# A change to a kernel

A Trainium2 kernel in raw Bass. Each change is traced through the code before it is run; then its result is given, and at the end why.

## The inputs

The reference program's inputs, by name, type and shape:

~~~text
x: float32 [2, 256, 128]
ctx_1024: float32 [2, 512, 128]
mask_BxS2_ff1: float32 [2, 512]
mask_SxS2_bk0: bool [256, 512]
mask_BxS2_ik1: int32 [2, 512]
L0_xattn_w_q: float32 [16, 128, 64]
L0_xattn_w_k: float32 [16, 128, 64]
L0_xattn_w_v: float32 [16, 128, 64]
L0_xattn_w_o: float32 [1024, 128]
L0_xattn_b_o: float32 [128]
L0_ffn_tile_sigs: float32 [8, 128]
L0_ffn_W: float32 [8, 128, 128]
L0_ffn_b: float32 [8, 128]
L1_xattn_Wq: float32 [128, 128]
L1_xattn_Wk: float32 [128, 128]
L1_xattn_Wv: float32 [128, 128]
L1_xattn_Wo: float32 [128, 128]
L1_ffn_Wq: float32 [128, 128]
L1_ffn_bq: float32 [128]
L1_ffn_Wk: float32 [128, 128]
L1_ffn_bk: float32 [128]
L1_ffn_Wv: float32 [128, 128]
L1_ffn_bv: float32 [128]
L1_ffn_Wo: float32 [128, 128]
L1_ffn_bo: float32 [128]
L1_ffn_ln1_g: float32 [128]
L1_ffn_ln1_b: float32 [128]
L1_ffn_ln2_g: float32 [128]
L1_ffn_ln2_b: float32 [128]
L1_ffn_gate_w: float32 [128, 8]
L1_ffn_gate_b: float32 [8]
L1_ffn_W1: float32 [8, 128, 512]
L1_ffn_b1: float32 [8, 512]
L1_ffn_W2: float32 [8, 512, 128]
L1_ffn_b2: float32 [8, 128]
L2_xattn_ln_gamma: float32 [128]
L2_xattn_ln_beta: float32 [128]
L2_xattn_w_q: float32 [128, 1024]
L2_xattn_w_kv: float32 [128, 2048]
L2_xattn_w_out: float32 [1024, 128]
L2_xattn_b_out: float32 [128]
L2_xattn_gate: float32 [1]
L2_ffn_weight: float32 [128, 128]
L2_ffn_bias: float32 [128]
L2_ffn_delta_w: float32 [128, 4]
L2_ffn_delta_act: float32 [1]
L3_xattn_Wq: float32 [128, 128]
L3_xattn_bq: float32 [128]
L3_xattn_Wk: float32 [128, 128]
L3_xattn_bk: float32 [128]
L3_xattn_Wv: float32 [128, 128]
L3_xattn_bv: float32 [128]
L3_ffn_attention_mask: float32 [4, 1, 512, 512]
L3_ffn_position_ids: int32 [4, 512]
L3_ffn_router_w: float32 [128, 1]
L3_ffn_router_b: float32 [1]
L3_ffn_wq: float32 [128, 128]
L3_ffn_wk: float32 [128, 128]
L3_ffn_wv: float32 [128, 128]
L3_ffn_wo: float32 [128, 128]
L3_ffn_w1: float32 [128, 512]
L3_ffn_w2: float32 [512, 128]
L3_ffn_ln1: float32 [128]
L3_ffn_ln2: float32 [128]
~~~

## The kernel

This version passes the check below. Parts that the changes do not touch are left out, as marked.

~~~python
from contextlib import ExitStack
import concourse.bass as bass
from concourse import mybir
F32 = mybir.dt.float32
F16 = mybir.dt.float16
BF16 = mybir.dt.bfloat16
I32 = mybir.dt.int32
U8 = mybir.dt.uint8
ALU = mybir.AluOpType
ACT = mybir.ActivationFunctionType
AX = mybir.AxisListType
P = 128
B, S, D = 2, 256, 128
SK = 512
NT = B * S // P
# ... lines 16 to 18 left out
H = 16
DH = 64
DN = 8
INNER = H * DH
NPAIR = INNER // P
E = 8
# ... lines 25 to 29 left out
BIG = 3.0e38
PARTS = ((0, 0), (1, 0), (0, 1))
# ... lines 32 to 37 stand in the diff
UPH = B * 2
UPI = HPI * UPH
# ... lines 40 to 70 left out
def build(nc, A, out, upto=8):
    with ExitStack() as ctx:
        def sb(name, shape, dt=F32):
            return ctx.enter_context(nc.sbuf_tensor(name, shape, dt))
        named = {}
        def sem(name):
            if name not in named:
                named[name] = ctx.enter_context(nc.semaphore(name.replace(".", "_")))
            return named[name]
        bank = {b: ctx.enter_context(nc.psum_tensor(f"ps{b}", [P, 512], F32))
                for b in ["S0", "S1", "S2", "S3", "T0", "T1", "O", "M"]}
        full = {b: sem(f"full_{b}") for b in bank}
# ... lines 83 to 85 left out
        def take(pe, name, b, times=1):
            at[name] = (b, fills[b])
            if fills[b]:
                pe.wait_ge(free[b], fills[b])
            fills[b] += times
            return bank[b]
        def filled(eng, name, n=0):
            b, k = at[name]
            eng.wait_ge(full[b], k + 1 + n)
            return bank[b]
        def emptied(eng, name, n=0):
            b, k = at[name]
            eng.wait_ge(free[b], k + 1 + n)
        def full_of(name):
            return full[at[name][0]]
        def free_of(name):
            return free[at[name][0]]
        X = sb("X", [P, NT, D])
        ident = sb("ident", [P, P])
# ... lines 105 to 112 left out
        before = sb("before", [P, E, E])
# ... lines 114 to 116 left out
        Amat = sb("Amat", [P, H, D])
        V = sb("V", [P, NC, INNER])
        O = sb("Oall", [P, NT, INNER])
# ... lines 120 to 124 left out
        HT = [O[:, 2 * k:2 * k + 2, :].rearrange("p a c -> p (a c)").rearrange("p (k t) -> p k t", k=NF)
              for k in range(2)]
# ... lines 127 to 135 stand in the diff
        PT = [sb(f"PT{k}", [P, SK]) for k in range(4)]
        PTH = [PT[k][:].bitcast(F16)[:, 0:SK] for k in range(4)]
# ... lines 138 to 154 left out
        XN = [sb(f"XN{k}", [P, NT, D]) for k in range(2)]
        XT = [sb(f"XT{k}", [P, TOK]) for k in range(2)]
        tmp = sb("tmp", [P, NT, D])
# ... lines 158 to 182 left out
        l3wo = sb("l3wo", [P, D])
        l3w1 = sb("l3w1", [P, F])
# ... lines 185 to 191 stand in the diff
        slot_f = sb("slot_f", [P, SLOTS])
        pick = sb("pick", [P, NT, GS])
# ... lines 194 to 219 stand in the diff
        h3 = sb("h3", [P, NF, GS])
        keep = sb("keep", [P, NT])
# ... lines 222 to 230 left out
        route_w = Amat[:, 0:E, :]
        OTN = PT[0][:]
        wrow = PT[0][:].rearrange("p (t j) -> p t j", t=NT)
# ... lines 234 to 241 stand in the diff
        rowp = {n: rows[:, ROW_AT[n], :] for n, _ in ROWS}
        colp = {n: cols[:, E * NF + k:E * NF + k + 1] for k, n in enumerate(COLS)}
# ... lines 244 to 249 left out
        def wide(t):
            return t.unsqueeze(1).broadcast_to([P, NT, D])
# ... lines 252 to 280 left out
        def pe_wide_values(pe, L, parts, banks="S0 S1 S2 S3"):
# ... lines 282 to 284 left out
            for n in parts:
                b = names[n % len(names)]
                ps = take(pe, f"{L}.V{n}", b)
                c, half = n // 2, n % 2
                pe.matmul(ps[:], ctxT[:, c * P:(c + 1) * P], bigw[:, 2, half * 512:(half + 1) * 512],
                          start=True, stop=True).then_inc(full[b], 1)
        def pe_attention(pe, a, KT, xT, last_v):
# ... lines 292 to 303 left out
            def reuse(name, k):
                b, base = at[name]
# ... lines 306 to 419 left out
            pe_tiles(pe, f"{name}.b", "O", lambda t: ohT[:, t * P:(t + 1) * P], lambda t: rows8[:], D)
# ... lines 421 to 428 left out
        def pe_l0f(pe):
# ... lines 430 to 440 left out
            for n in range(2 * NT):
                ps = take(pe, f"L0f.y{n}", f"S{n % 4}")
                half, t = n // NT, n % NT
# ... lines 444 to 463 left out
        def pe_l1f(pe):
# ... lines 465 to 484 left out
            def hidden(i, k2):
                par = k2 % 2
                pe.wait_ge(sem(f"ld.W1_{par}"), 16 * (i + k2 // 2 + 1))
                for k in range(NF):
                    b, base = at[f"moe.h{k}"]
                    pe.wait_ge(free[b], base + 2 * i + k2)
                    pe.matmul(bank[b][:], W1[par][:, k * P:(k + 1) * P], XT[0][:], start=True, stop=True)\
                        .then_inc(full[b], 1)
            def outputs(i, k2):
                b, base = at[f"moe.y{k2}"]
                pe.wait_ge(sem(f"ld.W2_{k2}"), 16 * (i + 1))
                pe.wait_ge(free[b], base + i)
# ... lines 497 to 502 left out
            def rounds(i, last):
                for k2 in range(2):
# ... lines 505 to 510 stand in the diff
                rounds(i, False)
            rounds(E // 2 - 1, True)
        def pe_l2x(pe):
            pe_wide_values(pe, "L2", range(6, 2 * NC))
            pe_ln(pe, "L2x", XN[1])
# ... lines 516 to 519 left out
        def pe_l2f(pe):
# ... lines 521 to 524 left out
            pe.transpose(ps[:, 0:P], sq[:, 9, :], ident[:]).then_inc(full["T0"], 1)
# ... lines 526 to 529 left out
        def pe_l3x(pe):
            pe_ln(pe, "L3x", XN[1])
            emptied(pe, "L3x.xt")
            pe_one(pe, "L3x.q", "M", sq[:, 10, :], XT[1][:])
            pe_attention(pe, L3X, KN, XT[1], ["L3x.v0", "L3x.v1"])
        def pe_l3f(pe):
# ... lines 536 to 543 stand in the diff
            pe_one(pe, "L3f.w", "M", rw_all[:], XT[0][:])
# ... lines 545 to 556 stand in the diff
                for q2 in range(2):
                    t2 = 2 * b + q2
                    for q1 in range(2):
# ... lines 560 to 570 stand in the diff
            pe.wait_ge(sem("ld.L3f"), 6 * 16)
# ... lines 572 to 577 stand in the diff
                mm = pe.transpose(ps[:, k * GS:(k + 1) * GS], ra[:, k * H:(k + 1) * H, :].rearrange("p h d -> p (h d)"),
# ... lines 579 to 605 stand in the diff
            pe.wait_ge(sem("L3f.hn"), 2)
            turned("L3f.x1T", hn[:])
            emptied(pe, "L3f.x1T")
            ps = take(pe, "L3f.h", "O")
            for k in range(NF):
                mm = pe.matmul(ps[:, k * GS:(k + 1) * GS], l3w1[:, k * P:(k + 1) * P], hnT[:], start=True, stop=True)
            mm.then_inc(full["O"], 1)
            emptied(pe, "L3f.h")
            ps = take(pe, "L3f.y", "O")
            for k in range(NF):
                mm = pe.matmul(ps[0:GS, 0:D], h3[:, k, :], l3w2[:, k, :], start=(k == 0), stop=(k == NF - 1))
            mm.then_inc(full["O"], 1)
# ... lines 618 to 620 left out
        def _(pe):
            pe.wait_ge(sem("ident"), 2)
# ... lines 623 to 652 left out
        def act_copy(act, name, dst, n=512):
            ps = filled(act, name)
            nc.scalar.copy(dst, ps[:, 0:n]).then_inc(free_of(name), 1)
        def act_high(act, name, dst, bias=None, scale=1.0):
            ps = filled(act, name)
            src = ps[:] if len(dst.shape) == 2 else ps[:].rearrange("p (k d) -> p k d", d=dst.shape[-1])
            if bias is None:
                ins = nc.scalar.mul(dst, src, scale)
            else:
                ins = nc.scalar.activation(dst, src, ACT.Identity, bias=bias)
# ... lines 663 to 676 left out
        def act_attention(act, a, last_mask=None):
# ... lines 678 to 686 left out
            def exps(i, j):
# ... lines 688 to 691 left out
                if not isinstance(i, int) or i * UPI + j >= 4:
                    b, base = at[f"{n}.T{j % 2}"]
# ... lines 694 to 701 left out
            def proj(h, hh):
                filled(act, f"{n}.proj", h)
                if not isinstance(h, int) or h >= 2:
                    b, base = at[f"{n}.S3"]
# ... lines 706 to 728 left out
        def act_moe(act):
# ... lines 730 to 732 left out
            def gelus(i, k2):
                for k in range(NF):
# ... lines 735 to 737 left out
                    nc.scalar.activation(HT[k2][:, k, :], ps[:], ACT.Gelu,
                                         bias=cols[:, bass.ds((2 * i + k2) * NF + k, 1)]).then_inc(free_of(f"moe.h{k}"), 1)
# ... lines 740 to 745 left out
        def _(act):
# ... lines 747 to 758 left out
            if upto >= 3:
                act_copy(act, "L1x.xt", XT[0][:])
                act_high(act, "L1x.q", q16[:, 0:TOK], scale=float(DN) ** -0.5)
# ... lines 762 to 764 left out
            if upto >= 4:
# ... lines 766 to 769 left out
                act_wide_prep(act, "L2")
# ... lines 771 to 776 stand in the diff
                act_copy(act, "L2x.xt", XT[1][:])
# ... lines 778 to 786 left out
            if upto >= 7:
                act_copy(act, "L3x.xt", XT[1][:])
# ... lines 789 to 798 stand in the diff
                    .then_inc(free_of("L3f.h"), 1)
        @block.vector
        def _(dve):
            chain = [0]
            def link(ins):
                chain[0] += 1
                ins.then_inc(sem("dve_chain"), 1)
                dve.wait_ge(sem("dve_chain"), chain[0])
            def ln(name, src, dst, meanwhile=()):
                for t in range(NT):
                    ins = dve.bn_stats(ln_st[:, t, :], src[:, t, :])
                link(ins)
                for t in range(NT):
                    ins = dve.bn_aggr(ln_mv[:, t, :], ln_st[:, t, :])
# ... lines 813 to 817 left out
                for t in range(NT):
                    dve.tensor_scalar(dst[:, t, :], src[:, t, :], ln_mv[:, t, 0:1], ln_rs[:, t:t + 1],
                                      ALU.subtract, ALU.mult).then_inc(sem(f"{name}.xn"), 1)
            def copy(name, dst, n=512):
                ps = filled(dve, name)
                dve.tensor_copy(dst, ps[:, 0:n]).then_inc(free_of(name), 1)
            def low(name, dst, high, bias=None, scale=None):
# ... lines 825 to 827 left out
                if bias is not None:
                    ins = dve.scalar_tensor_tensor(out=dst, in0=src, scalar=bias, in1=high, op0=ALU.add,
                                                   op1=ALU.subtract)
                elif scale is not None:
                    ins = dve.scalar_tensor_tensor(out=dst, in0=src, scalar=scale, in1=high, op0=ALU.mult,
                                                   op1=ALU.subtract)
                else:
                    ins = dve.tensor_tensor(dst, src, high, ALU.subtract)
                ins.then_inc(free_of(name), 1)
# ... lines 837 to 839 left out
            def wide_prep(L):
# ... lines 841 to 843 left out
                for g in range(1, 4, 2):
                    ps = filled(dve, f"{L}.A{g}")
                    dve.tensor_copy(Amat[:, heads(g), :], ps[:].rearrange("p (c d) -> p c d", c=4))\
                        .then_inc(free_of(f"{L}.A{g}"), 1)
# ... lines 848 to 852 left out
            def mask_prep():
                dve.wait_ge(sem("ld.mask_in"), 16)
                for q in range(2):
                    ins = dve.tensor_copy(tmp32[q], mask_in[:, q, :])
                link(ins)
                for q in range(2):
                    dve.tensor_reduce(any_key[:, q:q + 1], tmp32[q], AX.X, ALU.max)
                    ins = dve.tensor_scalar(mask_n[:, q, :], tmp32[q], 0.0, -1.0e9, ALU.is_equal, ALU.mult)
# ... lines 861 to 863 left out
            def attention(a, bias=None):
# ... lines 865 to 917 left out
                def norm(i, hh):
# ... lines 919 to 922 left out
                    dve.tensor_tensor(O[:, :, bass.ds(col, a.dv)],
                                      ps[:, 0:UPH * a.dv].rearrange("p (t v) -> p t v", t=UPH),
                                      rZ[:, hh % 2, :].unsqueeze(2).broadcast_to([P, UPH, a.dv]), ALU.mult)\
                        .then_inc(free["O"], 1)
# ... lines 927 to 962 left out
            def out_copies(a, chunks):
                for c in range(1, chunks, 2):
                    copy(f"{a.name}.oT{c}", OT[:, c, :])
            def add_out(name, bias):
                ps = filled(dve, name)
                link(dve.tensor_tensor(tmp[:], ps[:].rearrange("p (t d) -> p t d", t=NT), wide(bias), ALU.add))
                link(dve.tensor_tensor(X[:], X[:], tmp[:], ALU.add))
                dve.tensor_copy(small[:, 63:64], small[:, 62:63]).then_inc(free_of(name), 1)
            def choose(src, count):
# ... lines 972 to 982 stand in the diff
                    low(f"L1x.k{g}", KN[:, CTX + g * 512:CTX + (g + 1) * 512], KN[:, g * 512:(g + 1) * 512])
                else:
                    low(f"L1x.v{g}", VNL[:, 4 * g:4 * g + 4, :], VNH[:, 4 * g:4 * g + 4, :])
            def l0f():
                ln("L0f", X, XN[1], [lambda: l1x_low(0, "k"), lambda: l1x_low(1, "k")])
                for g in range(2):
                    l1x_low(g, "v")
                copy("vec", cols[:], NV)
                copy("L0f.sigT", signT[:], E)
# ... lines 992 to 994 left out
                dve.tensor_copy(small[:, 0:1], small[:, 62:63]).then_inc(sem("L0f.factors"), 1)
                done = [0] * NT
                for half in range(2):
                    for k in range(4):
                        for t in range(NT):
# ... lines 1000 to 1006 left out
                            ins = dve.scalar_tensor_tensor(out=X[:, t, :], in0=bank[f"S{t}"][:, k * P:(k + 1) * P],
                                                           scalar=oh8[:, t, 4 * half + k:4 * half + k + 1],
                                                           in1=X[:, t, :], op0=ALU.mult, op1=ALU.add)
                            if k < 3:
                                chain[0] += 1
                                done[t] = chain[0]
                                ins.then_inc(sem("dve_chain"), 1)
                            else:
                                ins.then_inc(free_of(f"L0f.y{n}"), 1)
# ... lines 1016 to 1019 left out
                dve.tensor_tensor(X[:], X[:], ps[:].rearrange("p (t d) -> p t d", t=NT), ALU.add)\
                    .then_inc(free_of("L0f.b"), 1)
                emptied(dve, "L0f.b")
            def copy_rows(name):
                ps = filled(dve, name)
                dve.tensor_copy(ohT[:], ps[0:E, :]).then_inc(free_of(name), 1)
            def l1x():
                ln("L1x", X, XN[0])
                low("L1x.q", q16[:, TOK:2 * TOK], q16[:, 0:TOK], scale=float(DN) ** -0.5)
                dve.tensor_copy(small[:, 0:1], small[:, 62:63]).then_inc(sem("L1x.keys"), 1)
# ... lines 1030 to 1032 left out
                dve.tensor_copy(small[:, 63:64], small[:, 62:63]).then_inc(free_of("L1x.y"), 1)
# ... lines 1034 to 1039 left out
            def l1f():
# ... lines 1041 to 1046 left out
                halves(q16[:, 0:TOK], q16[:, TOK:2 * TOK], Zt[:]).then_inc(free_of("L1f.q"), 1)
                low("L1f.k", KN[:, CTX:CTX + TOK], KN[:, 0:TOK], bias=colp["L1_ffn_bk"])
                ps = filled(dve, "L1f.v")
                link(dve.tensor_tensor(tmp[:], ps[:].rearrange("p (t d) -> p t d", t=NT),
                                       wide(rowp["L1_ffn_bv"]), ALU.add))
                halves(VNH[:, 0:NT, :], VNL[:, 0:NT, :], tmp[:]).then_inc(free_of("L1f.v"), 1)
                dve.tensor_copy(small[:, 0:1], small[:, 62:63]).then_inc(sem("L1f.keys"), 1)
                attention(L1F)
                ps = filled(dve, "L1f.y")
                dve.tensor_tensor(y_sb[:], ps[:].rearrange("p (t d) -> p t d", t=NT), wide(rowp["L1_ffn_bo"]),
                                  ALU.add).then_inc(free_of("L1f.y"), 1)
                emptied(dve, "L1f.y")
# ... lines 1059 to 1064 stand in the diff
                                  shortp["L1_ffn_gate_b"].unsqueeze(1).broadcast_to([P, NT, E]), ALU.add)\
                    .then_inc(free_of("L1f.gate"), 1)
                emptied(dve, "L1f.gate")
                link(dve.tensor_reduce(rank[:], sc8[:], AX.X, ALU.max))
                dve.tensor_tensor(sc8[:], sc8[:], rank[:].unsqueeze(2).broadcast_to([P, NT, E]), ALU.subtract)\
# ... lines 1070 to 1073 left out
                link(dve.tensor_reduce(rank[:], pr8[:], AX.X, ALU.add))
                link(dve.reciprocal(cnt[:], rank[:]))
                link(dve.tensor_tensor(pr8[:], pr8[:], cnt[:].unsqueeze(2).broadcast_to([P, NT, E]), ALU.mult))
                choose(pr8, 2)
                dve.tensor_tensor(oh8[:], oh8[:], pr8[:], ALU.mult).then_inc(sem("moe.factors"), 1)
                copy_rows("moe.cT")
                ps = filled(dve, "moe.b")
                dve.tensor_copy(acc[:], ps[:].rearrange("p (t d) -> p t d", t=NT)).then_inc(free_of("moe.b"), 1)
                emptied(dve, "moe.b")
                def add_up(i, k2):
# ... lines 1084 to 1088 left out
                    for t in range(NT):
                        ins = dve.scalar_tensor_tensor(out=acc[:, t, :], in0=ps[:, t * P:(t + 1) * P],
# ... lines 1091 to 1096 stand in the diff
                    add_up(i, 0)
                    add_up(i, 1)
# ... lines 1099 to 1101 left out
                link(scaled_add(acc, acc, "L1_ffn_ln2_g", "L1_ffn_ln2_b", XN[0]))
                link(dve.tensor_tensor(X[:], X[:], acc[:], ALU.add))
            def l2x():
                ln("L2a", X, y_sb, lows("L2", range(8, 10)))
# ... lines 1106 to 1108 left out
                scaled_add(XN[1], y_sb, "L2_xattn_ln_gamma", "L2_xattn_ln_beta", None).then_inc(sem("L2x.xn"), NT)
# ... lines 1110 to 1121 left out
                dve.tensor_copy(small[:, 63:64], small[:, 62:63]).then_inc(free_of("L2x.y"), 1)
# ... lines 1123 to 1127 left out
            def l3x_v(g):
# ... lines 1129 to 1132 left out
                halves(VNH[:, 4 * g:4 * g + 4, :], VNL[:, 4 * g:4 * g + 4, :], part[:])\
                    .then_inc(free_of(f"L3x.v{g}"), 1)
# ... lines 1135 to 1159 left out
            def l2f():
# ... lines 1161 to 1169 left out
                quantise(y_sb[:].rearrange("p t d -> p (t d)"), acc[:].rearrange("p t d -> p (t d)"), NT * NQ,
                         dlt[:, 4:5].broadcast_to([P, NT * NQ])).then_inc(sem("L2f.xn"), NT)
# ... lines 1172 to 1174 left out
            def l3x():
# ... lines 1176 to 1178 left out
                halves(Qst[0][:, 0:TOK], Qst[0][:, TOK:2 * TOK], Zt[:]).then_inc(free_of("L3x.q"), 1)
                emptied(dve, "L3x.q")
                dve.tensor_copy(small[:, 0:1], small[:, 62:63]).then_inc(sem("L3x.qst"), 1)
                dve.tensor_copy(small[:, 1:2], small[:, 62:63]).then_inc(sem("L3x.keys"), 1)
                attention(L3X, lambda j: row_b[:, (j // 2) * SK:(j // 2 + 1) * SK])
                emptied(dve, "L3x.O")
                link(dve.tensor_tensor(X[:], X[:], O[:, :, 0:D], ALU.add))
            def rms(src, gain, k):
                link(dve.tensor_tensor(hn[:], src, src, ALU.mult))
                link(dve.tensor_reduce(ss[:, 0:1], hn[:], AX.X, ALU.add))
                dve.tensor_scalar(ss[:, 1:2], ss[:, 0:1], 1.0 / D, 1e-6, ALU.mult, ALU.add)\
                    .then_inc(sem("L3f.ms"), 1)
# ... lines 1191 to 1204 stand in the diff
                emptied(dve, "L3f.w")
                link(dve.tensor_tensor(cmp1[:, :, 0:P], wrow, ident[:].unsqueeze(1).broadcast_to([P, NT, P]),
                                       ALU.mult))
                link(dve.tensor_reduce(wcol[:], cmp1[:, :, 0:P], AX.X, ALU.add))
                dve.tensor_copy(xw[:, :, D], wcol[:])
                dve.wait_ge(sem("consts"), 5)
                for t in range(NT):
# ... lines 1212 to 1225 stand in the diff
                                            ALU.is_equal)
# ... lines 1227 to 1306 stand in the diff
                dve.tensor_copy(o3T[:], ps[:, 0:GS]).then_inc(free_of("L3f.oT"), 1)
                ps = filled(dve, "L3f.o2")
                dve.tensor_tensor(x1[:], ps[0:GS, 0:D], xs[:, 0:D], ALU.add).then_inc(free_of("L3f.o2"), 1)
# ... lines 1310 to 1312 left out
                dve.tensor_copy(hnT[:], ps[:, 0:GS]).then_inc(free_of("L3f.x1T"), 1)
                ps = filled(dve, "L3f.y")
# ... lines 1315 to 1327 stand in the diff
            copy("ctxT1", ctxT[:, 512:1024])
            emptied(dve, "ctxT0")
# ... lines 1330 to 1355 left out
            dve.tensor_copy(small[:, 61:62], small[:, 62:63]).then_inc(sem("done"), 1)
        @block.gpsimd
        def _(pool):
# ... lines 1359 to 1361 left out
            def stage_A(a, L):
# ... lines 1363 to 1365 left out
                for h in range(2):
                    pool.tensor_copy(Ast[h][:], Amat[:, h, :]).then_inc(sem(f"{n}.ast"), 1)
# ... lines 1368 to 1399 left out
            pool.memset(ident[:], 0.0).then_inc(sem("ident"), 1)
            pool.wait_ge(sem("ident"), 1)
            pool.affine_select(out=ident[:], in_=ident[:], compare_op=ALU.not_equal, fill=1.0, base=0,
                               pattern=[[-1, P]], channel_multiplier=1).then_inc(sem("ident"), 1)
            pool.wait_ge(sem("half"), 1)
# ... lines 1405 to 1418 stand in the diff
            pool.iota(slot_i[:], [[1, SLOTS]], base=0, channel_multiplier=0).then_inc(sem("pconst"), 1)
            pool.wait_ge(sem("pconst"), 3)
            pool.tensor_copy(slot_f[:], slot_i[:]).then_inc(sem("pconst"), 1)
            pool.wait_ge(sem("pconst"), 4)
            pool.memset(slot_f[:, NSEL:SLOTS], -1.0).then_inc(sem("consts"), 1)
            pool.wait_ge(sem("consts"), 5)
            pool.memset(one[:], 1.0).then_inc(sem("consts"), 1)
            pool.memset(s_half[:], -0.5).then_inc(sem("pconst"), 1)
            pool.wait_ge(sem("pconst"), 5)
            pool.wait_ge(sem("consts"), 6)
# ... lines 1429 to 1453 left out
        def _(sp):
            tiles = "b (t p) d -> p (b t) d"
            sp.dma_start(X[:], A["x"].rearrange(tiles, p=P)).then_inc(sem("ld.x"), 16)
# ... lines 1457 to 1564 left out
~~~

## The check

Each version is built for the chip and then run in the instruction-level simulator with its race detector on. The run must end, and the outputs must be finite and agree with the reference within bounds. A version can fail by a data race, a semaphore race, a deadlock, NaN or inf, wrong values, a read of memory that it has not written, or a refusal by the build. The simulator fills memory that was never written with NaN and refuses most reads of bytes that still belong to an earlier tile.

## Change 1, to the kernel above

~~~diff
--- before.py
+++ after.py
@@ -32,6 +32,7 @@
 SLOTS = 32
 NSEL = int(0.125 * S) - 1
 GS = B * SLOTS
+NXW = D + 1 + DN
 PI = 3.141592653589793
 LN2 = 0.6931471805599453
 HPI = 2
@@ -127,9 +128,9 @@
         cmp1 = O[:, 0, :].rearrange("p (t j) -> p t j", t=NT)
         cmp2 = O[:, 1, :].rearrange("p (t j) -> p t j", t=NT)
         qm = O[:, 2, :].rearrange("p (h k) -> p h k", h=H)
-        s3 = O[0:GS, 3, :].rearrange("p (h k) -> p h k", h=H)
-        p3 = Amat[0:GS, 0:8, :].rearrange("p a c -> p (a c)").rearrange("p (h k) -> p h k", h=H)
-        p3T = Amat[0:GS, 8:16, :].rearrange("p a c -> p (a c)").rearrange("p (h k) -> p h k", h=H)
+        s3 = O[:, 3, 0:H * GS // 2].rearrange("p (k j) -> p k j", j=GS)
+        p3 = Amat[:, 0:4, :].rearrange("p a c -> p (a c)").rearrange("p (k j) -> p k j", j=GS)
+        p3T = Amat[0:GS, 8:16, :]
         Ast = [sb(f"Ast{k}", [P, D]) for k in range(2)]
         Qst = [sb(f"Qst{k}", [P, 2 * TOK], F16) for k in range(2)]
         Pb = [sb(f"Pb{k}", [P, SK]) for k in range(4)]
@@ -185,7 +186,7 @@
         l3w2 = sb("l3w2", [P, NF, D])
         rw_all = sb("rw_all", [P, P])
         wcol = sb("wcol", [P, NT])
-        earlier = sb("earlier", [P, 2, S])
+        later = sb("later", [P, 2, S])
         rank = sb("rank", [P, NT])
         cnt = sb("cnt", [P, NT])
         slot_i = sb("slot_i", [P, SLOTS], I32)
@@ -194,26 +195,28 @@
         amask = sb("amask", [P, NT, S])
         pos_i = sb("pos_i", [NT, P], I32)
         pos_f = sb("pos_f", [NT, P])
-        xw = sb("xw", [P, NT, D + 2])
-        G = sb("G", [P, NT, GS])
-        block_m = sb("block_m", [GS, GS])
-        sel_m = sb("sel_m", [GS, GS])
-        xs = sb("xs", [GS, D + 2])
+        xw = sb("xw", [P, NT, NXW])
+        G = sb("G", [P, NT, 2, GS])
+        block_m = sb("block_m", [P, GS])
+        sel_m = sb("sel_m", [P, GS])
+        par = sb("par", [P, 2])
+        twice = sb("twice", [P, GS])
+        xs = sb("xs", [GS, NXW])
         ss = sb("ss", [GS, 4])
         s_half = sb("s_half", [GS, 1])
         hn = sb("hn", [GS, D])
         hnT = sb("hnT", [P, GS])
         qkv = sb("qkv", [GS, 3, D])
-        inv = sb("inv", [GS, 4])
-        ang = sb("ang", [GS, 8])
-        ang2 = sb("ang2", [GS, 8])
-        trig = sb("trig", [GS, 8])
-        cosb = sb("cosb", [GS, 8])
-        sinb = sb("sinb", [GS, 8])
+        inv = sb("inv", [P, 4])
+        pos_p = sb("pos_p", [P, NT])
+        ang = sb("ang", [P, NT, 8])
+        ang2 = sb("ang2", [P, NT, 8])
         ra = sb("ra", [GS, 2 * H, DN])
         rb = sb("rb", [GS, 2 * H, DN])
         qkT = sb("qkT", [P, 2, GS])
-        mx3 = sb("mx3", [GS, H])
+        mx3 = sb("mx3", [P, H // 2])
+        rz3 = sb("rz3", [P, H // 2, 2])
+        o3p = sb("o3p", [P, D])
         o3 = sb("o3", [GS, D])
         o3T = sb("o3T", [P, GS])
         x1 = sb("x1", [GS, D])
@@ -234,8 +237,8 @@
         pickT = PT[1][0:GS, :]
         sc8 = sb("sc8", [P, NT, E])
         pr8 = sb("pr8", [P, NT, E])
-        g88 = sb("g88", [P, NT, E, E])
-        h88 = sb("h88", [P, NT, E, E])
+        g88 = tmp[:, 0:2, :].rearrange("p a (t e j) -> p (a t) e j", e=E, j=E)
+        h88 = tmp[:, 2:4, :].rearrange("p a (t e j) -> p (a t) e j", e=E, j=E)
         rk8 = sb("rk8", [P, NT, E])
         oh8 = sb("oh8", [P, NT, E])
         small = sb("small", [P, 64])
@@ -505,6 +508,9 @@
                     if not (last and k2 == 1):
                         hidden(i, k2 + 1)
                     outputs(i, k2)
+            pe.wait_ge(sem("L3f.posf"), 1)
+            ps = take(pe, "L3f.pos", "O")
+            pe.transpose(ps[:, 0:NT], pos_f[:], ident[0:NT, 0:NT]).then_inc(full["O"], 1)
             hidden(0, 0)
             pe_onehot_rows(pe, "moe", b2w)
             with pe.Fori(0, E // 2 - 1) as i:
@@ -536,8 +542,6 @@
             def turned(name, src, b="O", parts=GS):
                 ps = take(pe, name, b)
                 pe.transpose(ps[:, 0:parts], src, ident[0:parts, 0:parts]).then_inc(full[b], 1)
-            pe.wait_ge(sem("L3f.posf"), 1)
-            turned("L3f.pos", pos_f[:], "O", NT)
             pe_ln(pe, "L3f", XN[0])
             emptied(pe, "L3f.xt")
             pe.wait_ge(sem("L3f.rw"), 1)
@@ -545,12 +549,8 @@
             pe.wait_ge(sem("L3f.pick"), 1)
             ps = take(pe, "L3f.xs", "S3")
             for t in range(NT):
-                mm = pe.matmul(ps[0:GS, 0:D + 2], pick[:, t, :], xw[:, t, :], start=(t == 0), stop=(t == NT - 1))
+                mm = pe.matmul(ps[0:GS, 0:NXW], pick[:, t, :], xw[:, t, :], start=(t == 0), stop=(t == NT - 1))
             mm.then_inc(full["S3"], 1)
-            ps = take(pe, "L3f.pT", "S0")
-            for t in range(NT):
-                mm = pe.transpose(ps[0:GS, t * P:(t + 1) * P], pick[:, t, :], ident[:])
-            mm.then_inc(full["S0"], 1)
             pe.wait_ge(sem("ld.amask"), 2 * 16)
             ps = take(pe, "L3f.g", "S1")
             for b in range(B):
@@ -560,11 +560,6 @@
                         mm = pe.matmul(ps[:, t2 * GS:(t2 + 1) * GS], amask[:, 2 * b + q1, q2 * P:(q2 + 1) * P],
                                        pick[:, 2 * b + q1, :], start=(q1 == 0), stop=(q1 == 1))
             mm.then_inc(full["S1"], 1)
-            emptied(pe, "L3f.g")
-            ps = take(pe, "L3f.m", "S2")
-            for t in range(NT):
-                mm = pe.matmul(ps[0:GS, 0:GS], G[:, t, :], pick[:, t, :], start=(t == 0), stop=(t == NT - 1))
-            mm.then_inc(full["S2"], 1)
             pe.wait_ge(sem("L3f.hn"), 1)
             turned("L3f.hT", hn[:])
             emptied(pe, "L3f.hT")
@@ -572,6 +567,16 @@
             ps = take(pe, "L3f.qkv", "O")
             pe.matmul(ps[0:GS, 0:3 * D], hnT[:], l3w[:].rearrange("p k d -> p (k d)"), start=True, stop=True)\
                 .then_inc(full["O"], 1)
+            ps = take(pe, "L3f.pT", "S0")
+            for t in range(NT):
+                mm = pe.transpose(ps[0:GS, t * P:(t + 1) * P], pick[:, t, :], ident[:])
+            mm.then_inc(full["S0"], 1)
+            emptied(pe, "L3f.g")
+            ps = take(pe, "L3f.m", "S2")
+            for t in range(NT):
+                mm = pe.matmul(ps[:, 0:GS], G[:, t, :, :].rearrange("p r s -> p (r s)"), pick[:, t, :],
+                               start=(t == 0), stop=(t == NT - 1))
+            mm.then_inc(full["S2"], 1)
             pe.wait_ge(sem("L3f.rope"), 1)
             ps = take(pe, "L3f.qkT", "O")
             for k in range(2):
@@ -579,27 +584,27 @@
                                   ident[0:GS, 0:GS])
             mm.then_inc(full["O"], 1)
             pe.wait_ge(sem("L3f.qm"), 1)
-            for g in range(2):
-                ps = take(pe, f"L3f.s{g}", f"S{g}")
-                for k in range(8):
-                    mm = pe.matmul(ps[0:GS, k * GS:(k + 1) * GS], qm[:, 8 * g + k, :], qkT[:, 1, :],
-                                   start=True, stop=True)
-                mm.then_inc(full[f"S{g}"], 1)
+            ps = take(pe, "L3f.s", "S0")
+            for k in range(H // 2):
+                mm = pe.matmul(ps[:, k * GS:(k + 1) * GS], qm[:, 2 * k:2 * k + 2, :].rearrange("p r s -> p (r s)"),
+                               qkT[:, 1, :], start=True, stop=True)
+            mm.then_inc(full["S0"], 1)
             pe.wait_ge(sem("L3f.exp"), 1)
             for g in range(2):
                 ps = take(pe, f"L3f.pt{g}", f"S{2 + g}")
-                for k in range(8):
-                    mm = pe.transpose(ps[0:GS, k * GS:(k + 1) * GS], p3[:, 8 * g + k, :], ident[0:GS, 0:GS])
+                for k in range(4):
+                    mm = pe.transpose(ps[0:GS, k * P:(k + 1) * P], p3[:, 4 * g + k, :], ident[:])
                 mm.then_inc(full[f"S{2 + g}"], 1)
             for g in range(2):
                 emptied(pe, f"L3f.pt{g}")
             ps = take(pe, "L3f.o", "O")
-            for h in range(H):
-                mm = pe.matmul(ps[0:GS, h * DN:(h + 1) * DN], p3T[:, h, :], qkv[:, 2, h * DN:(h + 1) * DN],
+            for k in range(H // 2):
+                mm = pe.matmul(ps[:, k * 2 * DN:(k + 1) * 2 * DN], p3T[:, k, :], qkv[:, 2, k * 2 * DN:(k + 1) * 2 * DN],
                                start=True, stop=True)
             mm.then_inc(full["O"], 1)
             pe.wait_ge(sem("L3f.o3"), 1)
-            turned("L3f.oT", o3[:])
+            ps = take(pe, "L3f.oT", "O")
+            pe.matmul(ps[:, 0:GS], o3p[:], twice[:], start=True, stop=True).then_inc(full["O"], 1)
             emptied(pe, "L3f.oT")
             ps = take(pe, "L3f.o2", "O")
             pe.matmul(ps[0:GS, 0:D], o3T[:], l3wo[:], start=True, stop=True).then_inc(full["O"], 1)
@@ -771,6 +776,8 @@
                 act_copy(act, "L1g.xt", XT[0][:])
                 act_moe(act)
                 act_wide_values(act, "L2", range(6, 2 * NC))
+                act.wait_ge(sem("L3f.angle"), 1)
+                nc.scalar.activation(xw[:, :, D + 1:NXW], ang[:], ACT.Sin).then_inc(sem("L3f.trig"), 1)
             if upto >= 5:
                 act.wait_ge(sem("ld.short"), 16 * len(SHORT))
                 nc.scalar.activation(tanh_g[:], shortp["L2_xattn_gate"], ACT.Tanh).then_inc(sem("L2x.tanh"), 1)
@@ -789,10 +796,8 @@
                 act_attention(act, L3X)
             if upto >= 8:
                 act_copy(act, "L3f.xt", XT[0][:])
-                act.wait_ge(sem("L3f.angle"), 1)
-                nc.scalar.activation(trig[:], ang[:], ACT.Sin).then_inc(sem("L3f.trig"), 1)
                 act.wait_ge(sem("L3f.s3"), 1)
-                nc.scalar.activation(p3.rearrange("p h k -> p (h k)"), s3.rearrange("p h k -> p (h k)"),
+                nc.scalar.activation(p3.rearrange("p k j -> p (k j)"), s3.rearrange("p k j -> p (k j)"),
                                      ACT.Exp).then_inc(sem("L3f.exp"), 1)
                 ps = filled(act, "L3f.h")
                 nc.scalar.activation(h3[:].rearrange("p k s -> p (k s)"), ps[:, 0:NF * GS], ACT.Gelu_apprx_tanh)\
@@ -972,11 +977,11 @@
                 dve.wait_ge(sem("consts2"), 1)
                 e_ = src[:].unsqueeze(3).broadcast_to([P, NT, E, E])
                 j_ = src[:].unsqueeze(2).broadcast_to([P, NT, E, E])
-                dve.tensor_tensor(g88[:], j_, e_, ALU.is_gt)
-                link(dve.tensor_tensor(h88[:], j_, e_, ALU.is_equal))
-                link(dve.tensor_tensor(h88[:], h88[:], before[:].unsqueeze(1).broadcast_to([P, NT, E, E]), ALU.mult))
-                link(dve.tensor_tensor(g88[:], g88[:], h88[:], ALU.add))
-                link(dve.tensor_reduce(rk8[:], g88[:], AX.X, ALU.add))
+                dve.tensor_tensor(g88, j_, e_, ALU.is_gt)
+                link(dve.tensor_tensor(h88, j_, e_, ALU.is_equal))
+                link(dve.tensor_tensor(h88, h88, before[:].unsqueeze(1).broadcast_to([P, NT, E, E]), ALU.mult))
+                link(dve.tensor_tensor(g88, g88, h88, ALU.add))
+                link(dve.tensor_reduce(rk8[:], g88, AX.X, ALU.add))
                 link(dve.tensor_scalar(oh8[:], rk8[:], count - 0.5, None, ALU.is_lt))
             def l1x_low(g, k):
                 if k == "k":
@@ -1059,6 +1064,7 @@
                 ln("L1fn", y_sb, y_sb)
                 dve.wait_ge(sem("L1fn.xn"), NT)
                 scaled_add(XN[0], y_sb, "L1_ffn_ln1_g", "L1_ffn_ln1_b", XN[1]).then_inc(sem("L1g.xn"), NT)
+                l3_positions()
                 ps = filled(dve, "L1f.gate")
                 dve.wait_ge(sem("ld.short"), 16 * len(SHORT))
                 dve.tensor_tensor(sc8[:], ps[:, 0:NT * E].rearrange("p (t e) -> p t e", e=E),
@@ -1091,6 +1097,7 @@
                                                        scalar=oh8[:, t, bass.ds(2 * i + k2, 1)], in1=acc[:, t, :],
                                                        op0=ALU.mult, op1=ALU.add)
                     ins.then_inc(free_of(f"moe.y{k2}"), 1)
+                l3_angles()
                 add_up(0, 0)
                 add_up(0, 1)
                 with dve.Fori(1, E // 2) as i:
@@ -1191,14 +1198,46 @@
                 dve.wait_ge(sem("L3f.rms"), k)
                 dve.scalar_tensor_tensor(out=hn[:], in0=src, scalar=ss[:, 2:3], in1=rowp[gain][0:GS, :],
                                          op0=ALU.mult, op1=ALU.mult).then_inc(sem("L3f.hn"), 1)
-            def l3f():
+            def l3_constants():
+                dve.memset(pick[:], 0.0)
+                dve.memset(par[:], 0.0)
+                link(dve.memset(block_m[:], -1.0e30))
+                for r in range(2):
+                    dve.memset(par[r * GS:(r + 1) * GS, r:r + 1], 1.0)
+                    for b in range(B):
+                        p0 = r * GS + b * SLOTS
+                        ins = dve.memset(block_m[p0:p0 + SLOTS, b * SLOTS:b * SLOTS + NSEL], 0.0)
+                for k in range(4):
+                    ins = dve.memset(inv[:, k:k + 1], 10000.0 ** (-k / 4.0))
+                link(ins)
+            def l3_positions():
                 dve.wait_ge(sem("ld.pos"), 2 * 16)
                 dve.tensor_copy(pos_f[:], pos_i[:]).then_inc(sem("L3f.posf"), 1)
                 dve.tensor_copy(rw_all[:], colp["L3_ffn_router_w"].broadcast_to([P, P])).then_inc(sem("L3f.rw"), 1)
+                dve.tensor_tensor(twice[:], ident[:, 0:GS], ident[:, GS:2 * GS], ALU.add).then_inc(sem("L3f.twice"), 1)
+            def l3_angles():
+                copy("L3f.pos", pos_p[:], NT)
+                emptied(dve, "L3f.pos")
+                a0, a1 = ang[:, :, 0:4], ang[:, :, 4:8]
+                b0, b1 = ang2[:, :, 0:4], ang2[:, :, 4:8]
+                link(dve.tensor_tensor(a0, inv[:].unsqueeze(1).broadcast_to([P, NT, 4]),
+                                       pos_p[:].unsqueeze(2).broadcast_to([P, NT, 4]), ALU.mult))
+                link(dve.tensor_scalar(b0, a0, 1.0 / (2 * PI), None, ALU.mult))
+                link(dve.tensor_scalar(b0, b0, 1.5 * 2.0 ** 23, None, ALU.add))
+                link(dve.tensor_scalar(b0, b0, 1.5 * 2.0 ** 23, None, ALU.subtract))
+                link(dve.scalar_tensor_tensor(out=a0, in0=b0, scalar=-6.28125, in1=a0, op0=ALU.mult, op1=ALU.add))
+                link(dve.scalar_tensor_tensor(out=a0, in0=b0, scalar=-(2 * PI - 6.28125), in1=a0, op0=ALU.mult,
+                                              op1=ALU.add))
+                link(dve.tensor_scalar(a1, a0, PI / 2, None, ALU.add))
+                link(dve.tensor_scalar(b1, a1, PI, -2 * PI, ALU.is_gt, ALU.mult))
+                link(dve.tensor_tensor(a1, a1, b1, ALU.add))
+                dve.tensor_scalar(ang[:], ang[:], -3.1415925, 3.1415925, ALU.max, ALU.min)\
+                    .then_inc(sem("L3f.angle"), 1)
+            def l3f():
                 ln("L3f", X, XN[0])
                 dve.wait_ge(sem("L3f.xn"), NT)
                 dve.tensor_copy(xw[:, :, 0:D], XN[0][:])
-                copy("L3f.pos", xw[:, :, D + 1], NT)
+                dve.wait_ge(sem("L3f.trig"), 1)
                 ps = filled(dve, "L3f.w")
                 dve.tensor_scalar(wrow.rearrange("p t j -> p (t j)"), ps[:], shortp["L3_ffn_router_b"], None,
                                   ALU.add).then_inc(free_of("L3f.w"), 1)
@@ -1212,14 +1251,13 @@
                     b, q = t // 2, t % 2
                     batch = wrow[:, 2 * b:2 * b + 2, :].rearrange("p t j -> p (t j)")
                     dve.tensor_scalar(cmp2[:, t, :], batch, wcol[:, t:t + 1], None, ALU.is_ge)
-                    link(dve.scalar_tensor_tensor(out=cmp1[:, t, :], in0=batch, scalar=wcol[:, t:t + 1],
-                                                  in1=earlier[:, q, :], op0=ALU.is_equal, op1=ALU.mult))
-                    link(dve.scalar_tensor_tensor(out=cmp1[:, t, :], in0=batch, scalar=wcol[:, t:t + 1],
-                                                  in1=cmp1[:, t, :], op0=ALU.is_gt, op1=ALU.add))
-                dve.tensor_reduce(rank[:], cmp1, AX.X, ALU.add)
-                link(dve.tensor_reduce(cnt[:], cmp2, AX.X, ALU.add))
+                    ins = dve.scalar_tensor_tensor(out=cmp1[:, t, :], in0=batch, scalar=wcol[:, t:t + 1],
+                                                   in1=later[:, q, :], op0=ALU.is_equal, op1=ALU.mult)
+                link(ins)
+                dve.tensor_reduce(cnt[:], cmp2, AX.X, ALU.add)
+                link(dve.tensor_reduce(rank[:], cmp1, AX.X, ALU.add))
                 dve.tensor_scalar(keep[:], cnt[:], NSEL + 0.5, None, ALU.is_gt)
-                link(dve.memset(pick[:], 0.0))
+                link(dve.tensor_tensor(rank[:], cnt[:], rank[:], ALU.subtract))
                 for t in range(NT):
                     b = t // 2
                     ins = dve.tensor_scalar(pick[:, t, b * SLOTS:(b + 1) * SLOTS], slot_f[:], rank[:, t:t + 1], None,
@@ -1227,80 +1265,64 @@
                 link(ins)
                 dve.tensor_copy(small[:, 0:1], small[:, 62:63]).then_inc(sem("L3f.pick"), 1)
                 ps = filled(dve, "L3f.xs")
-                dve.tensor_copy(xs[:], ps[0:GS, 0:D + 2]).then_inc(free_of("L3f.xs"), 1)
+                dve.tensor_copy(xs[:], ps[0:GS, 0:NXW]).then_inc(free_of("L3f.xs"), 1)
                 emptied(dve, "L3f.xs")
                 rms(xs[:, 0:D], "L3_ffn_ln1", 1)
-                ps = filled(dve, "L3f.pT")
-                dve.tensor_copy(pickT, ps[0:GS, :]).then_inc(free_of("L3f.pT"), 1)
                 ps = filled(dve, "L3f.g")
-                dve.tensor_copy(G[:].rearrange("p t s -> p (t s)"), ps[:, 0:NT * GS]).then_inc(free_of("L3f.g"), 1)
-                pos = xs[:, D + 1:D + 2]
-                for k in range(4):
-                    dve.memset(inv[:, k:k + 1], 10000.0 ** (-k / 4.0))
-                link(dve.memset(small[:, 2:3], 0.0))
-                link(dve.tensor_scalar(ang[:, 0:4], inv[:], pos, None, ALU.mult))
-                link(dve.tensor_scalar(ang2[:, 0:4], ang[:, 0:4], 1.0 / (2 * PI), None, ALU.mult))
-                link(dve.tensor_scalar(ang2[:, 0:4], ang2[:, 0:4], 1.5 * 2.0 ** 23, None, ALU.add))
-                link(dve.tensor_scalar(ang2[:, 0:4], ang2[:, 0:4], 1.5 * 2.0 ** 23, None, ALU.subtract))
-                link(dve.scalar_tensor_tensor(out=ang[:, 0:4], in0=ang2[:, 0:4], scalar=-6.28125, in1=ang[:, 0:4],
-                                              op0=ALU.mult, op1=ALU.add))
-                link(dve.scalar_tensor_tensor(out=ang[:, 0:4], in0=ang2[:, 0:4], scalar=-(2 * PI - 6.28125),
-                                              in1=ang[:, 0:4], op0=ALU.mult, op1=ALU.add))
-                link(dve.tensor_scalar(ang[:, 4:8], ang[:, 0:4], PI / 2, None, ALU.add))
-                link(dve.tensor_scalar(ang2[:, 4:8], ang[:, 4:8], PI, -2 * PI, ALU.is_gt, ALU.mult))
-                link(dve.tensor_tensor(ang[:, 4:8], ang[:, 4:8], ang2[:, 4:8], ALU.add))
-                dve.tensor_scalar(ang[:], ang[:], -3.1415925, 3.1415925, ALU.max, ALU.min)\
-                    .then_inc(sem("L3f.angle"), 1)
+                dve.tensor_copy(G[:], ps[:, 0:NT * GS].rearrange("p (t s) -> p t s", t=NT).unsqueeze(2)
+                                .broadcast_to([P, NT, 2, GS])).then_inc(free_of("L3f.g"), 1)
                 ps = filled(dve, "L3f.hT")
                 dve.tensor_copy(hnT[:], ps[:, 0:GS]).then_inc(free_of("L3f.hT"), 1)
-                dve.wait_ge(sem("L3f.trig"), 1)
-                dve.tensor_copy(cosb[:, 0:4], trig[:, 4:8])
-                dve.tensor_copy(cosb[:, 4:8], trig[:, 4:8])
-                dve.tensor_scalar(sinb[:, 0:4], trig[:, 0:4], -1.0, None, ALU.mult)
-                link(dve.tensor_copy(sinb[:, 4:8], trig[:, 0:4]))
+                for t in range(NT):
+                    ins = dve.scalar_tensor_tensor(out=X[:, t, :], in0=XN[0][:, t, :], scalar=keep[:, t:t + 1],
+                                                   in1=X[:, t, :], op0=ALU.mult, op1=ALU.add)
+                link(ins)
                 ps = filled(dve, "L3f.qkv")
                 dve.tensor_copy(qkv[:].rearrange("p k d -> p (k d)"), ps[0:GS, 0:3 * D]).then_inc(free_of("L3f.qkv"), 1)
                 emptied(dve, "L3f.qkv")
                 qk = qkv[:, 0:2, :].rearrange("p k (h d) -> p (k h) d", d=DN)
-                dve.tensor_tensor(ra[:], qk, cosb[:].unsqueeze(1).broadcast_to([GS, 2 * H, DN]), ALU.mult)
-                dve.tensor_tensor(rb[:, :, 0:4], qk[:, :, 4:8], sinb[:, 0:4].unsqueeze(1).broadcast_to([GS, 2 * H, 4]),
-                                  ALU.mult)
-                link(dve.tensor_tensor(rb[:, :, 4:8], qk[:, :, 0:4],
-                                       sinb[:, 4:8].unsqueeze(1).broadcast_to([GS, 2 * H, 4]), ALU.mult))
-                dve.tensor_tensor(ra[:], ra[:], rb[:], ALU.add).then_inc(sem("L3f.rope"), 1)
-                link(dve.memset(block_m[:], -1.0e30))
-                for b in range(B):
-                    ins = dve.memset(block_m[b * SLOTS:(b + 1) * SLOTS, b * SLOTS:b * SLOTS + NSEL], 0.0)
-                link(ins)
+                half = [GS, 2 * H, DN // 2]
+                sin = xs[:, D + 1:D + 5].unsqueeze(1).broadcast_to(half)
+                cos = xs[:, D + 5:D + 9].unsqueeze(1).broadcast_to(half)
+                dve.tensor_tensor(ra[:, :, 0:4], qk[:, :, 0:4], cos, ALU.mult)
+                dve.tensor_tensor(ra[:, :, 4:8], qk[:, :, 4:8], cos, ALU.mult)
+                dve.tensor_tensor(rb[:, :, 0:4], qk[:, :, 4:8], sin, ALU.mult)
+                link(dve.tensor_tensor(rb[:, :, 4:8], qk[:, :, 0:4], sin, ALU.mult))
+                dve.tensor_tensor(ra[:, :, 0:4], ra[:, :, 0:4], rb[:, :, 0:4], ALU.subtract)
+                dve.tensor_tensor(ra[:, :, 4:8], ra[:, :, 4:8], rb[:, :, 4:8], ALU.add).then_inc(sem("L3f.rope"), 1)
+                ps = filled(dve, "L3f.pT")
+                dve.tensor_copy(pickT, ps[0:GS, :]).then_inc(free_of("L3f.pT"), 1)
                 ps = filled(dve, "L3f.m")
-                dve.tensor_tensor(sel_m[:], ps[0:GS, 0:GS], block_m[:], ALU.add).then_inc(free_of("L3f.m"), 1)
+                dve.tensor_tensor(sel_m[:], ps[:, 0:GS], block_m[:], ALU.add).then_inc(free_of("L3f.m"), 1)
                 ps = filled(dve, "L3f.qkT")
                 dve.tensor_copy(qkT[:].rearrange("p k s -> p (k s)"), ps[:, 0:2 * GS]).then_inc(free_of("L3f.qkT"), 1)
                 emptied(dve, "L3f.qkT")
                 dve.tensor_tensor(qm, qkT[:, 0, :].unsqueeze(1).broadcast_to([P, H, GS]),
                                   heads_of[:].unsqueeze(2).broadcast_to([P, H, GS]), ALU.mult).then_inc(sem("L3f.qm"), 1)
                 emptied(dve, "L3f.m")
-                for g in range(2):
-                    ps = filled(dve, f"L3f.s{g}")
-                    dve.tensor_tensor(s3[:, 8 * g:8 * g + 8, :], ps[0:GS, :].rearrange("p (h k) -> p h k", h=8),
-                                      sel_m[:].unsqueeze(1).broadcast_to([GS, 8, GS]), ALU.add)\
-                        .then_inc(free_of(f"L3f.s{g}"), 1)
-                for g in range(2):
-                    emptied(dve, f"L3f.s{g}")
+                pairs = [P, H // 2, GS]
+                ps = filled(dve, "L3f.s")
+                dve.tensor_tensor(s3, ps[:].rearrange("p (k j) -> p k j", j=GS), sel_m[:].unsqueeze(1).broadcast_to(pairs),
+                                  ALU.add).then_inc(free_of("L3f.s"), 1)
+                emptied(dve, "L3f.s")
                 link(dve.tensor_reduce(mx3[:], s3, AX.X, ALU.max))
-                dve.tensor_tensor(s3, s3, mx3[:].unsqueeze(2).broadcast_to([GS, H, GS]), ALU.subtract)\
+                dve.tensor_tensor(s3, s3, mx3[:].unsqueeze(2).broadcast_to(pairs), ALU.subtract)\
                     .then_inc(sem("L3f.s3"), 1)
                 dve.wait_ge(sem("L3f.exp"), 1)
                 link(dve.tensor_reduce(mx3[:], p3, AX.X, ALU.add))
                 link(dve.reciprocal(mx3[:], mx3[:]))
+                link(dve.tensor_tensor(rz3[:], mx3[:].unsqueeze(2).broadcast_to([P, H // 2, 2]),
+                                       par[:].unsqueeze(1).broadcast_to([P, H // 2, 2]), ALU.mult))
                 for g in range(2):
                     ps = filled(dve, f"L3f.pt{g}")
-                    dve.tensor_copy(p3T[:, 8 * g:8 * g + 8, :], ps[0:GS, :].rearrange("p (h k) -> p h k", h=8))\
+                    dve.tensor_copy(p3T[:, 4 * g:4 * g + 4, :].rearrange("p k s -> p (k s)"), ps[0:GS, :])\
                         .then_inc(free_of(f"L3f.pt{g}"), 1)
                 ps = filled(dve, "L3f.o")
-                link(dve.tensor_tensor(o3[:].rearrange("p (h d) -> p h d", d=DN),
-                                       ps[0:GS, 0:D].rearrange("p (h d) -> p h d", d=DN),
-                                       mx3[:].unsqueeze(2).broadcast_to([GS, H, DN]), ALU.mult))
+                dve.wait_ge(sem("L3f.twice"), 1)
+                link(dve.tensor_tensor(o3p[:].rearrange("p (h d) -> p h d", d=DN),
+                                       ps[:, 0:D].rearrange("p (h d) -> p h d", d=DN),
+                                       rz3[:].rearrange("p k r -> p (k r)").unsqueeze(2).broadcast_to([P, H, DN]),
+                                       ALU.mult))
                 dve.tensor_copy(small[:, 3:4], small[:, 62:63]).then_inc(free_of("L3f.o"), 1)
                 dve.tensor_copy(small[:, 4:5], small[:, 62:63]).then_inc(sem("L3f.o3"), 1)
                 ps = filled(dve, "L3f.oT")
@@ -1315,13 +1337,10 @@
                 dve.tensor_tensor(x1[:], ps[0:GS, 0:D], x1[:], ALU.add).then_inc(free_of("L3f.y"), 1)
                 emptied(dve, "L3f.y")
                 dve.tensor_scalar(o3[:], x1[:], xs[:, D:D + 1], None, ALU.mult).then_inc(sem("L3f.proc"), 1)
-                for t in range(NT):
-                    ins = dve.scalar_tensor_tensor(out=X[:, t, :], in0=XN[0][:, t, :], scalar=keep[:, t:t + 1],
-                                                   in1=X[:, t, :], op0=ALU.mult, op1=ALU.add)
-                link(ins)
                 ps = filled(dve, "L3f.sc")
                 link(dve.tensor_tensor(X[:], X[:], ps[:].rearrange("p (t d) -> p t d", t=NT), ALU.add))
             link(dve.memset(small[:], 0.0))
+            l3_constants()
             dve.memset(minus_half[:], -0.5).then_inc(sem("half"), 1)
             dve.wait_ge(sem("ld.x"), 16)
             ln("L0x", X, XN[0])
@@ -1405,14 +1424,14 @@
             rstd("L0x")
             pool.memset(heads_of[:], float(DN) ** -0.5).then_inc(sem("consts"), 1)
             pool.memset(before[:], 1.0).then_inc(sem("consts"), 1)
-            pool.memset(earlier[:], 1.0).then_inc(sem("consts"), 1)
+            pool.memset(later[:], 1.0).then_inc(sem("consts"), 1)
             pool.wait_ge(sem("consts"), 3)
             pool.affine_select(out=heads_of[:], in_=heads_of[:], compare_op=ALU.is_ge, fill=0.0, base=0,
                                pattern=[[-DN, H]], channel_multiplier=1).then_inc(sem("pconst"), 1)
             pool.affine_select(out=before[:], in_=before[:], compare_op=ALU.is_gt, fill=0.0, base=0,
                                pattern=[[1, E], [-1, E]], channel_multiplier=0).then_inc(sem("consts2"), 1)
-            pool.affine_select(out=earlier[:], in_=earlier[:], compare_op=ALU.is_gt, fill=0.0, base=0,
-                               pattern=[[P, 2], [-1, S]], channel_multiplier=1).then_inc(sem("consts"), 1)
+            pool.affine_select(out=later[:], in_=later[:], compare_op=ALU.is_gt, fill=0.0, base=1,
+                               pattern=[[-P, 2], [1, S]], channel_multiplier=-1).then_inc(sem("consts"), 1)
             pool.wait_ge(sem("pconst"), 1)
             pool.affine_select(out=heads_of[:], in_=heads_of[:], compare_op=ALU.is_ge, fill=0.0, base=DN - 1,
                                pattern=[[DN, H]], channel_multiplier=-1).then_inc(sem("pconst"), 1)
~~~

### Trace

1. The diff, in order.
- Constants: `NXW = D + 1 + DN` = 137.
- Views: `s3`, `p3` and `p3T` become pair layouts in O and Amat.
- Tiles: `earlier` becomes `later`. `xw`, `G`, `block_m`, `sel_m`, `xs`, `inv`, `ang`, `ang2` and `mx3` are reshaped. `par`, `twice`, `pos_p`, `rz3` and `o3p` are new; `trig`, `cosb` and `sinb` go.
- `g88`/`h88` become views of `tmp`.
- PE: the position transpose moves from `pe_l3f` into `pe_l1f`, bank O. `L3f.pT` and `L3f.m` move after `L3f.qkv`; scores need one fill of S0; PT, O and oT matmuls are reshaped.
- ACT: Sin moves to the end of the upto>=4 block and writes `xw`.
- DVE: `choose` drops `[:]`; `l3_positions()` enters before `L1f.gate`; `l3_angles()` enters before `add_up(0, 0)`; `l3_constants()` runs at the start; the `l3f` body is reworked and the keep update is earlier.
- Pool: affine_select for `later`.

2. Shapes of the new views. `tmp[:, 0:2, :]` holds 2*128 = 256 elements; with e=8, j=8, t=2 it gives [P, 4, 8, 8], and `h88` takes the other half. `s3` takes 16*64/2 = 512 elements as [P, 8, 64]; `p3` takes 4*128 = 512 the same way. `p3T` is [64, 8, 128]. All counts close. Space: `g88` and `h88` gave 2*1024 bytes back, while `G` grows 1024, `o3p` adds 512 and `twice` 256, with `xw` +112; no net growth of note.

3. `l3_constants`: does any start partition or ordering fail? `par[r * GS:(r + 1) * GS, r:r + 1]` starts at 0 and 64; block_m rows start at p0 = 0, 32, 64, 96 with 32 partitions each. The zero and -1e30 fills precede `link(dve.memset(block_m[:], -1.0e30))`, which waits for completion before the partial writes. The last `link(ins)` closes the `inv` writes.

4. `later`: value is 1 - 128q + j - p > 0, so it is one for j >= p + 128q, self included. cnt counts values >= own; subtracting equal values at or after self leaves greater values plus earlier ties. For the top value cnt=1, ties=1, rank 0. For the middle and last the same identity holds, and the rank is the old one. `link(dve.tensor_reduce(rank...` precedes the subtraction.

5. `twice` reads `ident`, which Pool writes. DVE reaches this point after consuming PE transposes, and PE began with `pe.wait_ge(sem("ident"), 2)`; ordered transitively. Both inputs start at partition 0. `rw_all` reads `cols`, copied in `l0f` by `copy("vec", cols[:], NV)`. The load behind `ld.pos` is issued in lines left out; where the SP queue places it is not visible.

6. Next, the moved position transpose. PE, in `pe_l1f`, now runs:
`pe.wait_ge(sem("L3f.posf"), 1)`; `ps = take(pe, "L3f.pos", "O")`; transpose with `.then_inc(full["O"], 1)`; `hidden(0, 0)`; `pe_onehot_rows(pe, "moe", b2w)`.
Is posf available? DVE issues `l3_positions()` right after the `L1g.xn` increment and before waiting on the gate, so this wait can be met. If the gate sits in O, the take is released by DVE's gate read with `.then_inc(free_of("L1f.gate"), 1)`. PE therefore gets through the transpose.

7. Who frees `L3f.pos`? The only reader is `copy("L3f.pos", pos_p[:], NT)` inside `l3_angles()`. Call fills[O] = k when the position is taken: full[O] goes to k+1, and free[O] stays k until that copy. fills[O] is now k+1.

8. What does PE need from O before DVE reaches that copy? The one-hot helper ends with `pe_tiles(pe, f"{name}.b", "O", ...)`, here moe.b. DVE's `filled(dve, "moe.b")` looks up `at["moe.b"]`, and `take` is the printed place that records it, with its wait: `if fills[b]: pe.wait_ge(free[b], fills[b])`. For moe.b that is free[O] >= k+1 at least. This is the increment of the position copy, and no other fill stands between to supply it.

9. DVE's order by real statements: `l3_positions()`, gate softmax, `choose(pr8, 2)`, `moe.factors`, `copy_rows("moe.cT")`, then `ps = filled(dve, "moe.b")`, the copy to `acc`, `emptied(dve, "moe.b")`, the definition of `add_up`, and only then `l3_angles()`. `filled` waits full[O] >= k+2. full[O] is k+1 and rises only when PE passes its free[O] >= k+1. So PE waits for DVE's position copy, and DVE, one statement group before that copy, waits for PE's moe.b. That is a cycle.

10. Can another engine break it? The ACT gelus free S-type banks under `moe.h{k}`; nothing there reads `L3f.pos`. Attention's `free["O"]` increments belong to earlier fills, already consumed. If the left-out part of the helper put moe.cT in O too, PE would stop even sooner, and DVE would stop at `copy_rows`. The order inside each queue is fixed program order, so no schedule avoids it.

11. Remaining places, briefly. Sin on ACT waits `L3f.angle`, which `l3_angles` would post, and DVE waits `L3f.trig` only in `l3f`; fine if reached. `ang` [P, 4, 8] matches `xw[:, :, D + 1:NXW]`, 8 wide. `G` is copied from PSUM with a stride-0 source dim, legal for VectorE.

12. RoPE: `ra` low half is q0*cos - q1*sin, high half q1*cos + q0*sin, the same as the old signs. The block-diagonal use of `par` keeps r=0 rows for even heads and r=1 for odd heads, and `twice` folds 128 rows to 64. The values look right.

13. `tmp` under `g88`: in `l1f` the last reader printed is `halves(..., tmp[:])` on DVE, with many linked instructions before `choose`; in `l0f` the neighbours are partly left out. No certain fault appears there.

14. Weighing: nothing printed suggests a build refusal or an earlier race. The certain fault on every schedule is bank O held by `L3f.pos` while moe.b needs it and DVE needs moe.b first. The forecast is a hang in the L1 feed-forward section, PE stuck at the free[O] wait and DVE at full[O].

Verdict before the run: it deadlocks (chance of passing: 3 in 100).

### Result

The version deadlocked.

~~~text
DeadlockException: Deadlock detected!
simulate(): machine quiescent with 29 timeline(s) still parked — deadlock:
  core 0 I-2676: parked on SemWait { wait: SyncWait { sync_type: semaphore, id: 114, ant_name: Some("free_O"), wait_mode: sem_ge_imm, wait_value: Some(52), wait_reg: None }, receive_overhead_ns: 29 }
  core 0 I-4703: parked on SemWait { wait: SyncWait { sync_type: semaphore, id: 100, ant_name: Some("full_S0"), wait_mode: sem_ge_imm, wait_value: Some(63), wait_reg: None }, receive_overhead_ns: 8 }
  core 0 I-6259: parked on SemWait { wait: SyncWait { sync_type: semaphore, id: 106, ant_name: Some("full_O"), wait_mode: sem_ge_imm, wait_value: Some(53), wait_reg: None }, receive_overhead_ns: 7 }
[cut]
~~~

## Trying a fix

Steps 7 to 9 found it: with k = 51, `free_O` at 52 is PE's wait for the position copy, `full_O` at 53 DVE's wait for the next O fill, `moe.cT` or `moe.b`. The copy must precede both reads.

~~~diff
--- before.py
+++ after.py
@@ -1083,4 +1083,5 @@
                 choose(pr8, 2)
                 dve.tensor_tensor(oh8[:], oh8[:], pr8[:], ALU.mult).then_inc(sem("moe.factors"), 1)
+                l3_angles()
                 copy_rows("moe.cT")
                 ps = filled(dve, "moe.b")
@@ -1098,5 +1099,4 @@
                                                        op0=ALU.mult, op1=ALU.add)
                     ins.then_inc(free_of(f"moe.y{k2}"), 1)
-                l3_angles()
                 add_up(0, 0)
                 add_up(0, 1)
~~~

PE transposes the positions before it waits for any one-hot row, and `L3f.posf` and the gate read come earlier on DVE. DVE can therefore copy the positions, raise `free_O` to 52 and go on to `moe.cT` and `moe.b`, whichever of them uses O. No count or space changes. The remaining risk is a fault further on, in the reworked `l3f`, the moved Sin or the views in `tmp`, which the deadlock hid. Chance of passing: 82 in 100.

The patched version passed the check.

The run confirms that the cycle is gone and shows no later fault; the patched version was not run on a chip. Nor does it show which read blocked: "The copy must precede both reads" holds for `moe.cT` only if that fill is in O, and its bank is not printed. The patch cures the fault. It gives up the angle arithmetic's place behind both reads; by the code, moving only `copy("L3f.pos", pos_p[:], NT)` before both reads would break the cycle too.

## Why change 1 failed

The rule comes from the code: `take` waits for the release of the bank's previous fill. Before the change `pe_l3f` took the position fill, and `l3f` copied it before `filled(dve, "L3f.w")`, so the moe fills of O were long past. The skill's overview says engines have separate streams that synchronize only through semaphores, so a chip would hang too (not run).

The trace in hindsight. Steps 7 to 9 decided it, and the patched version's pass bears them out.

Step 8's "no other fill stands between" holds only if moe.cT is not in O; step 10 allows for that, and no run settles it. Step 10's "S-type banks" for `moe.h` rests on lines left out. And step 13's "last reader" of `tmp` in `l1f` is only the last one printed: `halves`, `attention` and `scaled_add` are not fully printed.

The first run stopped before the `l3f` values of steps 4 and 12 were used. The patched version keeps those lines and passes the check.

To carry over. When a PSUM fill or its reader is moved, list the next fill of the same bank and check that the reader stands, in its own engine's order, before any wait for that next fill or for anything that the filling engine does after it.
